# A change to a kernel

A Trainium2 kernel in raw Bass. Each change is traced through the code before it is run; then its result is given, and at the end why.

## The inputs

From the reference program:

~~~python
kernel_name = 'mk_gnn_preln_d1_gnn_r32_5e6e5a'
_drawn_inputs = setup_inputs
def setup_inputs(seed: int=0):
    np.random.seed(seed)
    _w = jnp.asarray
    def _rec_inputs():
        import jax
        import jax.numpy as jnp
        _gk = jax.random.key(seed)
        x = -0.0003713 + 1 * jax.random.normal(jax.random.fold_in(_gk, 1), (50000, 256), jnp.float32)
        src = jax.random.randint(jax.random.fold_in(_gk, 2), (25000,), 0, 50000, jnp.int32)
        dst = jnp.minimum((50000 * jax.random.uniform(jax.random.fold_in(_gk, 3), (25000,)) ** 2.0).astype(jnp.int32), 49999)
        _o = jnp.argsort(dst, stable=True)
        src = src[_o]
        dst = dst[_o]
        edge_attr_256 = -6.47781e-05 + 0.999943 * jax.random.normal(jax.random.fold_in(_gk, 12), (25000, 256), jnp.float32)
        return (x, src, dst, edge_attr_256)
    x, src, dst, edge_attr_256 = _rec_inputs()
    def _L0_gnn_setup():
        import jax, jax.numpy as jnp
        import numpy as np
        N_NODES = 50000
        N_EDGES = 25000
        DIM2 = 256
        N_TYPES = 256
        N_HEADS = 4
        TEMP = 1.0
        key = jax.random.key(seed)
        ks = jax.random.split(key, 8)
        src_embedding = jax.random.normal(ks[0], (N_NODES, DIM2), jnp.float32)
        edge_embedding = jax.random.normal(ks[1], (N_EDGES, DIM2), jnp.float32)
        src_idx = jax.random.randint(ks[2], (N_EDGES,), 0, N_NODES)
        dst_idx = jax.random.randint(ks[3], (N_EDGES,), 0, N_NODES)
        W_fc = jax.random.normal(ks[4], (N_TYPES, DIM2), jnp.float32) / np.sqrt(DIM2)
        b_fc = jnp.zeros((N_TYPES,), jnp.float32)
        Q = jax.random.normal(ks[5], (N_HEADS, N_TYPES), jnp.float32) / np.sqrt(N_TYPES)
        Wg = jax.random.normal(ks[6], (N_HEADS, N_TYPES), jnp.float32) / np.sqrt(N_TYPES)
        bg = jnp.zeros((N_HEADS,), jnp.float32)
        return {'src_embedding': src_embedding, 'edge_embedding': edge_embedding, 'W_fc': W_fc, 'b_fc': b_fc, 'Q': Q, 'Wg': Wg, 'bg': bg, 'src_idx': src_idx, 'dst_idx': dst_idx}
    _L0_gnn_all = _L0_gnn_setup()
    _L0_gnn_in = {k: v for k, v in _L0_gnn_all.items() if k in ('W_fc', 'b_fc', 'Q', 'Wg', 'bg')}
    del _L0_gnn_all
    return {'x': x, 'src': src, 'dst': dst, 'edge_attr_256': edge_attr_256, 'L0_gnn_W_fc': _L0_gnn_in['W_fc'], 'L0_gnn_b_fc': _L0_gnn_in['b_fc'], 'L0_gnn_Q': _L0_gnn_in['Q'], 'L0_gnn_Wg': _L0_gnn_in['Wg'], 'L0_gnn_bg': _L0_gnn_in['bg']}
def setup_inputs(seed=0):
    import zlib
    import numpy as np
    out = dict(_drawn_inputs(seed))
    spreads = {'L0_gnn_b_fc': (0.0, 0.737), 'L0_gnn_bg': (0.0, 0.8)}
    factors = {'L0_gnn_Q': 6.237, 'L0_gnn_Wg': 8.0}
    for name, (base, spread) in spreads.items():
        noise = np.random.default_rng([zlib.crc32(name.encode()), seed]).standard_normal(out[name].shape)
        drawn = base * np.exp(spread * noise) if base else spread * noise
        out[name] = jnp.asarray(drawn.astype(out[name].dtype))
    for name, factor in factors.items():
        out[name] = (out[name] * factor).astype(out[name].dtype)
    return out
~~~

## The kernel

This version passes the check below. Parts that the changes do not touch are left out, as marked.

~~~python
from contextlib import ExitStack
import concourse.bass as bass
from concourse import mybir
F32 = mybir.dt.float32
I32 = mybir.dt.int32
ALU = mybir.AluOpType
ACT = mybir.ActivationFunctionType
AX = mybir.AxisListType
P = 128
BIG = 1.0e30
LN_EPS = 1e-5
BODY = 16
LEAD = 7
ADD_LAG, TURN_LAG, RELU_LAG, MUL_LAG, OUT_LAG = 1, 2, 3, 4, 6
def gnn_layer(nc, x, src, dst, edge_attr, w_fc, b_fc, q_w, g_w, b_g, out):
    N, D = x.shape
    E = src.shape[0]
    T = w_fc.shape[0]
    H = q_w.shape[0]
    K = 2 * H
    C = 2 * H + 1
    KD, KT = D // P, T // P
    TILES = -(-E // P)
    LAST = E - (TILES - 1) * P
    BLK = -(-TILES // P)
    TP = BLK * P
    NODES = -(-N // P)
# ... lines 28 to 30 left out
    NT = T + K
    RING = 124
    QUADS = -(-TILES // 4)
    STAGE = 8
    SPILL = TILES - RING - STAGE
    BEHIND = 12
    TURNS_IN = (0, 1, 6)
    assert RING % 4 == 0 and SPILL % STAGE == 0 and SPILL <= RING and TILES % 4 == 0
    GROUP = 4
    GROUPS = -(-NODES // GROUP)
    STEPS = TILES + NODES - 1
    AHEAD = 12
    HALF = AHEAD // 2
    TURNS = STEPS // AHEAD
# ... lines 45 to 49 left out
    SLOTS = POS // 4
    assert STEPS % HALF and HALF % 3 == 0 and STEPS + AHEAD < 1024 and GROUPS < 128 and POS <= 16
    assert all((j * 683) >> 13 == j // POS for j in range(NODES))
    FULL = N // (GROUP * P)
    assert GROUPS == FULL + 1 and FULL % 2 == 1
    LAST_WHOLE = (N - FULL * GROUP * P) // P
    XS, YS = 4, 4
# ... lines 57 to 61 left out
    with ExitStack() as ctx:
        def sb(name, shape, dt=F32):
            return ctx.enter_context(nc.sbuf_tensor(name, shape, dt))
        def sem(name):
            return ctx.enter_context(nc.semaphore(name))
        bank = ctx.enter_context(nc.psum_tensor("bank", [P, 8, 512], F32))
        p_keep = sb("p_keep", [P, RING + STAGE, T])
        arena = sb("arena", [P, 10240])
        logits = sb("logits", [P, TP, K])
        w_all = sb("w_all", [P, KD, NT])
        bias = sb("bias", [P, NT])
        ident = sb("ident", [P, P])
        ones = sb("ones", [P, P])
        step_tile = sb("step_tile", [P, STEPS])
        rel = sb("rel", [P, STEPS])
        wgt = sb("wgt", [P, STEPS])
        dst_f = sb("dst_f", [P, BLK, P])
        idx = sb("idx", [P, TP], I32)
        spread = sb("spread", [P, AHEAD, P])
        zero = sb("zero", [P, 1])
        stats = sb("stats", [P, BODY, 6])
        mv = sb("mv", [P, BODY, 2])
        rstd = sb("rstd", [P, BODY])
# ... lines 85 to 90 stand in the diff
        node_i = sb("node_i", [P, BLK], I32)
        path = sb("path", [P, HALVES, WORDS], I32)
        path_of = path[0:1, :, :].rearrange("p t w -> p (t w)")
        few = sb("few", [P, 2 * P], I32)
        needs_of, done_of, free_of = few[0:1, :], few[32:33, :], few[64:65, :]
        o = 0
        xg = arena[:, o:o + BODY * D].rearrange("p (t d) -> p t d", d=D); o += BODY * D
        ea = arena[:, o:o + BODY * D].rearrange("p (t d) -> p t d", d=D); o += BODY * D
# ... lines 99 to 117 stand in the diff
        o = 0
        w_nat = tail[:, o:o + KT * D].rearrange("p (c d) -> p c d", c=KT); o += KT * D
        b_rep = tail[:, o:o + KT * P].rearrange("p (c e) -> p c e", c=KT); o += KT * P
        q_t = tail[:, o:o + KT * K].rearrange("p (c k) -> p c k", c=KT); o += KT * K
        qg = tail[0:K, o:o + T]; o += T
        b_col = tail[:, o:o + KT]; o += KT
        before = tail[:, o:o + BLK * STEPS].rearrange("p (b s) -> p b s", b=BLK); o += BLK * STEPS
# ... lines 125 to 133 left out
        assert o <= 32 * T, o
        src_i = p_keep[:, RING - 34, :].rearrange("p (b e) -> p b e", b=BLK).bitcast(I32)
        dst_i = p_keep[:, RING - 33, :].rearrange("p (b e) -> p b e", b=BLK).bitcast(I32)
        pads_set = sem("pads_set")
        src_in, dst_in, w_in = sem("src_in"), sem("dst_in"), sem("w_in")
# ... lines 139 to 145 stand in the diff
        dve_step, pool_step = sem("dve_step"), sem("pool_step")
        gathered = [sem(f"gathered{k}") for k in range(BODY)]
        ea_in = [sem(f"ea_in{k}") for k in range(4)]
        stats_done, mv_done = sem("stats_done"), sem("mv_done")
        std_done, rstd_done, norm_ready = sem("std_done"), sem("rstd_done"), sem("norm_ready")
# ... lines 151 to 158 stand in the diff
        p_ready, zeroed = sem("p_ready"), sem("zeroed")
        reloaded = [sem("reloaded0"), sem("reloaded1")]
        sig_done, summed = sem("sig_done"), sem("summed")
        x_in = [sem(f"x_in{k}") for k in range(XS)]
        x_pool = [sem(f"x_pool{k}") for k in range(XS)]
        stored = [sem(f"stored{k}") for k in range(YS)]
        def rows_of(t):
            return LAST if t == TILES - 1 else P
        def x_row(t):
            return p_keep[0:rows_of(t), t, :] if t < RING else xg[0:rows_of(t), t % BODY, :]
        bound_by_shape = "the slot is below RING + STAGE and the place below POS by how the table is made"
# ... lines 170 to 176 stand in the diff
                whole = (TILES - 1) * P
                sp.dma_start(tile[:, 0, :], dram[0:P * P].rearrange("(t e) -> t e", e=P)).then_inc(done_, 16)
                sp.dma_start(tile[0:TILES - 1 - P, 1, :],
# ... lines 180 to 185 stand in the diff
            with nc.allow_non_contiguous_dma(reason="one column of biases, once"):
                sp.dma_start(b_col, b_fc.rearrange("(c p) -> p c", p=P)).then_inc(w_in, 16)
            sp.dma_start(bias[:, 0:T], b_fc.rearrange("(a n) -> a n", a=1).broadcast_to([P, T])).then_inc(w_in, 16)
            sp.dma_start(bg_b[:, :], b_g.rearrange("(a n) -> a n", a=1).broadcast_to([P, H])).then_inc(w_in, 16)
            ea_rows = edge_attr[0:(TILES - 1) * P, :].rearrange("(t p) d -> p t d", p=P)
            def load_ea(quad):
                if quad >= 4:
                    sp.wait_ge(added, 4 * quad - BODY + 4)
                to = ea[:, 4 * (quad % 4):4 * (quad % 4) + 4, :]
                if quad < QUADS - 1:
                    sp.dma_start(to, ea_rows[:, 4 * quad:4 * quad + 4, :]).then_inc(ea_in[quad % 4], 16)
                else:
                    sp.dma_start(to[:, 0:3, :], ea_rows[:, 4 * quad:4 * quad + 3, :]).then_inc(ea_in[quad % 4], 16)
                    sp.dma_start(to[0:LAST, 3, :], edge_attr[(TILES - 1) * P:E, :]).then_inc(ea_in[quad % 4], 16)
# ... lines 200 to 224 left out
            sp.wait_ge(reloaded[0], 16)
            sp.sem_inc(p_ready, 4)
            with sp.Fori(1, SPILL // 8) as pair:
                reload(2 * pair, 0)
                sp.wait_ge(reloaded[1], 16 * pair)
                sp.sem_inc(p_ready, 4)
                reload(2 * pair + 1, 1)
                sp.wait_ge(reloaded[0], 16 * pair + 16)
                sp.sem_inc(p_ready, 4)
            sp.wait_ge(reloaded[1], 16 * (SPILL // 8))
            sp.sem_inc(p_ready, 4 + STAGE)
        @block.gpsimd
# ... lines 237 to 242 stand in the diff
                               pattern=[[-1, P]], channel_multiplier=1).then_inc(const_set, 1)
            pool.memset(ones[:, :], 1.0).then_inc(const_set, 1)
            pool.iota(count_i, pattern=[[1, STEPS]], base=0, channel_multiplier=0).then_inc(const_set, 1)
            pool.iota(tile_i[:, :], pattern=[[P, BLK]], base=0, channel_multiplier=1).then_inc(const_set, 1)
            pool.memset(eps[:, :], LN_EPS).then_inc(const_set, 1)
            pool.memset(zero[:, :], 0.0).then_inc(const_set, 1)
            pool.memset(path[0:1, HALVES - 1, :], GROUPS).then_inc(const_set, 1)
            pool.memset(logits[:, TILES - 1:TP, :], 0.0).then_inc(const_set, 1)
# ... lines 251 to 280 left out
            for g in range(FULL - FULL % 4, GROUPS):
                slot = g % 4
# ... lines 283 to 290 left out
                ins = pool.tensor_tensor(yout[:, slot, 0:whole, :], yout[:, slot, 0:whole, :],
                                         xin[:, slot, 0:whole, :], ALU.add)
                if g == FULL:
# ... lines 294 to 296 left out
                    ins = pool.tensor_tensor(yout[0:left, slot, whole, :], yout[0:left, slot, whole, :],
# ... lines 298 to 300 left out
        def _(act):
            def normalize(t):
# ... lines 303 to 306 left out
                nc.scalar.activation(u[0:n, t % 4, :], x_row(t), ACT.Relu, bias=negmr[0:n, m:m + 1],
                                     scale=rstd[0:n, m:m + 1]).then_inc(ln_done, 1)
# ... lines 309 to 316 left out
            def root(t):
                m = t % BODY
                act.wait_ge(mv_done, t + 4)
                nc.scalar.activation(rstd[:, m:m + 4], mv[:, m:m + 4, 1], ACT.Sqrt, bias=eps[:, 0:1]).then_inc(std_done, 1)
            act.wait_ge(const_set, 8)
            for k in range(4 - LEAD, TILES + RELU_LAG):
                if 0 <= k < TILES:
                    normalize(k)
                if 0 <= k - RELU_LAG:
# ... lines 326 to 348 stand in the diff
                              x[FULL * GROUP * P:last_row, :].rearrange("(t p) d -> p t d", p=P)
                              ).then_inc(x_in[slot], 16)
                act.dma_start(xin[0:N % P, slot, LAST_WHOLE, :], x[last_row:N, :]).then_inc(x_in[slot], 16)
            def places(z, n):
                return bank[:, 2 * z:2 * z + 2, :].rearrange("p b (h t) -> p (b h) t", h=2)[:, 0:n, :]
            def sigmoid(g, k, steps):
                act.wait_ge(stepped, steps)
                nc.scalar.activation(yout[:, k % YS, :, :], places(k % SLOTS, GROUP), ACT.Sigmoid).then_inc(sig_done, 1)
            def steps_of(three):
                word = act.value_load(done_of[:, bass.ds(three, 1)], min_val=0, max_val=(1 << 30) - 1)
                return word & 1023, (word >> 10) & 1023, word >> 20
# ... lines 360 to 367 stand in the diff
                if k >= YS:
                    act.wait_ge(stored[k % YS], 16 * (k // YS))
                sigmoid(k, k, steps[k % 3])
                act.wait_ge(sig_done, k + 1)
# ... lines 372 to 401 left out
            slot = FULL % YS
            act.wait_ge(stored[slot], 16 * (FULL // YS))
            act.wait_ge(stepped, STEPS + AHEAD)
            last = places(FULL % SLOTS, LAST_WHOLE + 1)
# ... lines 406 to 416 left out
        def _(pe):
            pe.wait_ge(const_set, 8)
            pe.wait_ge(src_f32, 1)
            for b in range(BLK):
                last = nc.tensor.transpose(bank[:, 6, b * P:(b + 1) * P], src_f[:, b, :], ident[:, :])
            last.then_inc(src_turned, 1)
            pe.wait_ge(w_in, 96)
            for c in range(KD):
                for t in range(KT):
                    last = nc.tensor.transpose(bank[:, 7, c * T + t * P:c * T + (t + 1) * P],
                                               w_nat[:, t, c * P:(c + 1) * P], ident[:, :])
            last.then_inc(w_turned, 1)
            for t in range(KT):
                last = nc.tensor.transpose(bank[:, 5, t * K:(t + 1) * K], qg[:, t * P:(t + 1) * P],
# ... lines 431 to 434 left out
            for c in range(KD + 1):
                for t in range(KT):
                    lhs = b_rep[:, t, :] if c == KD else w_nat[:, t, c * P:(c + 1) * P]
                    last = nc.tensor.matmul(bank[:, 4, c * K:(c + 1) * K], lhs, q_t[:, t, :],
                                            start=(t == 0), stop=(t == KT - 1))
            last.then_inc(wq_done, 1)
            def by_step(rows, sel, b0, done_sem):
                for n, cols in ((0, slice(0, 512)), (1, slice(512, STEPS))):
                    for b in range(BLK):
                        last = nc.tensor.matmul(bank[:, b0 + n, 0:cols.stop - cols.start], rows(b), sel[:, b, cols],
                                                start=(b == 0), stop=(b == BLK - 1))
                last.then_inc(done_sem, 1)
# ... lines 447 to 455 left out
            def turn(t):
# ... lines 457 to 460 left out
                for c in range(KD):
                    last = nc.tensor.transpose(bank[:, TURNS_IN[t % len(TURNS_IN)], c * P:c * P + n],
                                               u[0:n, t % 4, c * P:(c + 1) * P], ident[0:n, 0:n])
                last.then_inc(turned, 1)
            def multiply(t):
# ... lines 466 to 469 left out
                for c in range(KD):
                    last = nc.tensor.matmul(bank[0:n, 2 + t % 4, 0:NT], msg_t[:, t % 4, c, 0:n], w_all[:, c, :],
                                            start=(c == 0), stop=(c == KD - 1))
                last.then_inc(multiplied, 1)
# ... lines 474 to 476 left out
                if 0 <= k - MUL_LAG:
                    multiply(k - MUL_LAG)
            pe.wait_ge(p_out, TILES)
            for k in range(K):
# ... lines 481 to 510 stand in the diff
                _, words = nc.values_load_multi_w_load_instructions(
                    path_of[:, bass.ds(half * WORDS, WORDS)], engines=[mybir.EngineType.PE], min_val=0,
                    max_val=(RING + STAGE) * T, skip_runtime_bounds_check_because=bound_by_shape)
                for k in range(n):
# ... lines 515 to 531 left out
        def _(dve):
            steps = [0]
            def then(ins):
                steps[0] += 1
                ins.then_inc(dve_step, 1)
                dve.wait_ge(dve_step, steps[0])
# ... lines 538 to 552 left out
            v.tensor_copy(q_t, bank[:, 5, 0:KT * K].rearrange("p (c k) -> p c k", c=KT)).then_inc(q_t_ready, 1)
# ... lines 554 to 559 left out
            for b in range(BLK):
                v.tensor_scalar(before[:, b, :], count_f[:, :], step_of[:, b:b + 1], None, ALU.is_gt)
                v.tensor_scalar(ended[:, b, :], count_f[:, GROUP:GROUP * P + GROUP:GROUP], node_of[:, b:b + 1], None,
                                ALU.is_gt)
                ins = v.tensor_scalar(diag[:, b, :], ident[:, :], step_of[:, b:b + 1], None, ALU.mult)
            then(ins)
# ... lines 566 to 572 stand in the diff
            then(v.tensor_copy(step_tile[:, :], flat[:, 0:STEPS]))
            for b in range(BLK):
                ins = v.tensor_scalar(sel_0[:, b, :], step_tile[:, :], tile_f[:, b:b + 1], None, ALU.is_equal)
            then(ins)
            dve.sem_inc(sel_ready, 1)
# ... lines 578 to 624 left out
            def evict(t):
                n = rows_of(t)
                if t < RING:
                    to = p_keep[:, t, :]
                else:
                    slot = RING + (t - RING) % STAGE
                    to = p_keep[:, slot, :]
# ... lines 632 to 644 left out
            def invert(t):
                m, c = t % BODY, t // 4 + 1
                dve.wait_ge(std_done, c)
                v.reciprocal(rstd[:, m:m + 4], rstd[:, m:m + 4]).then_inc(rstd_done, 1)
                dve.wait_ge(rstd_done, c)
                v.scalar_tensor_tensor(negmr[:, m:m + 4], mv[:, m:m + 4, 0], -1.0, rstd[:, m:m + 4],
                                       ALU.mult, ALU.mult).then_inc(norm_ready, 1)
            for k in range(-LEAD, TILES + OUT_LAG):
# ... lines 653 to 655 left out
                    add_edge(k - ADD_LAG)
                if 0 <= k - OUT_LAG:
                    evict(k - OUT_LAG)
                if (k + LEAD) % 4 == 3 and k + LEAD < TILES:
# ... lines 660 to 786 stand in the diff
                for k in range(k0, k0 + n):
                    v.tensor_scalar(spread[:, k, :], bank[:, 7, P:2 * P], rel[:, bass.ds(s0 + k, 1)],
                                    wgt[:, bass.ds(s0 + k, 1)], ALU.is_equal, ALU.mult).then_inc(spread_ready, 1)
            def need(n):
# ... lines 791 to 797 stand in the diff
            s0 = TURNS * AHEAD
            need(2 * TURNS)
            spreads(s0, 0, HALF)
            dve.wait_ge(p_ready, TILES)
# ... lines 802 to 822 left out
~~~

## The check

Each version is built for the chip and then run in the instruction-level simulator with its race detector on. The run must end, and the outputs must be finite and agree with the reference within bounds. A version can fail by a data race, a semaphore race, a deadlock, NaN or inf, wrong values, a read of memory that it has not written, or a refusal by the build. The simulator fills memory that was never written with NaN and refuses most reads of bytes that still belong to an earlier tile.

## Change 1, to the kernel above

~~~diff
--- before.py
+++ after.py
@@ -85,6 +85,8 @@
         negmr = sb("negmr", [P, BODY])
         eps = sb("eps", [P, 1])
         bg_b = sb("bg_b", [P, H])
+        next_i = sb("next_i", [P, BLK, 2], I32)
+        next_f = sb("next_f", [P, BLK, 2])
         tile_f = sb("tile_f", [P, BLK])
         tile_i = sb("tile_i", [P, BLK], I32)
         node_of = sb("node_of", [P, BLK])
@@ -99,19 +101,55 @@
         u = arena[:, o:o + 4 * D].rearrange("p (t d) -> p t d", d=D); o += 4 * D
         msg_t = arena[:, o:o + 4 * D].rearrange("p (t c e) -> p t c e", c=KD, e=P); o += 4 * D
         assert o <= 10240
-        o = 0
         RW = BLK * P
-        val = arena[:, o:o + C * RW].rearrange("p (k e) -> p k e", k=C); o += C * RW
+        o = XS * GROUP * D
         run = arena[:, o:o + C * RW].rearrange("p (k e) -> p k e", k=C); o += C * RW
         tot = arena[:, o:o + C * RW].rearrange("p (k e) -> p k e", k=C); o += C * RW
-        flag = arena[:, o:o + 6 * RW].rearrange("p (k e) -> p k e", k=6); o += 6 * RW
-        row_b = arena[0:C, o:o + 6 * (TP + 1)].rearrange("p (k t) -> p k t", k=6); o += 6 * (TP + 1)
-        carry = arena[:, o:o + BLK * 2 * C].rearrange("p (b s k) -> p b s k", b=BLK, s=2); o += BLK * 2 * C
-        assert o <= 10240
-        row_a = logits[0:C, :, :].rearrange("p t k -> p (t k)")[:, 0:7 * (TP + 1)].rearrange("p (k t) -> p k t", k=7)
-        sel_1 = arena[:, C * RW:C * RW + BLK * STEPS].rearrange("p (b s) -> p b s", b=BLK)
-        assert BLK * STEPS <= C * RW
-        ends = tot[:, 0, 0:BLK * 2 * C].rearrange("p (b s k) -> p b s k", b=BLK, s=2)
+        joins = arena[:, o:o + RW + 1]; o += RW + 1
+        neg = arena[:, o:o + RW + 1]; o += RW + 1
+        in_first = arena[:, o:o + RW]; o += RW
+        in_last = arena[:, o:o + RW]; o += RW
+        end = arena[:, o:o + RW]; o += RW
+        def small(base, o, *dims):
+            n = 1
+            for d in dims:
+                n *= d
+            flat_ = base[:, o:o + n]
+            names = "abcd"[:len(dims)]
+            if len(dims) > 1:
+                flat_ = flat_.rearrange("p (" + " ".join(names) + ") -> p " + " ".join(names),
+                                        **{k: d for k, d in zip(names[1:], dims[1:])})
+            return flat_, o + n
+        cm, o = small(arena, o, BLK, 2)
+        one_node, o = small(arena, o, BLK)
+        wc, o = small(arena, o, BLK, 2)
+        cneg, o = small(arena, o, BLK, 2)
+        wneg, o = small(arena, o, BLK)
+        keep_cols, o = small(arena, o, BLK, 2, C)
+        far_m, o = small(arena, o, BLK, 2, H)
+        m_all, o = small(arena, o, BLK, 2, H)
+        ex, o = small(arena, o, BLK, 2, H)
+        dg, o = small(arena, o, BLK, 2)
+        mn, o = small(arena, o, BLK, 2, H)
+        mx, o = small(arena, o, BLK, 2)
+        assert o <= 10240, o
+        after_rows = logits[:, :, :].rearrange("p t k -> p (t k)")
+        top = after_rows[:, 0:H * RW].rearrange("p (k e) -> p k e", k=H)
+        o = H * RW
+        chain = after_rows[0:C, o:o + 2 * (TP + 1)].rearrange("p (s t) -> p s t", s=2)
+        chain_pads = after_rows[0:C, o:o + 2 * (TP + 1):2 * (TP + 1) - 1]; o += 2 * (TP + 1)
+        own, o = small(after_rows, o, BLK, 2, C)
+        far, o = small(after_rows, o, BLK, 2, C)
+        far_w, o = small(after_rows, o, BLK, 2, C)
+        se, o = small(after_rows, o, BLK, 2)
+        gain, o = small(after_rows, o, BLK, 2, H)
+        assert o <= TP * K, o
+        sel_1 = after_rows[:, 0:BLK * STEPS].rearrange("p (b s) -> p b s", b=BLK)
+        assert BLK * STEPS <= H * RW + 2 * (TP + 1)
+        spare = spread[:, :, :].rearrange("p k n -> p (k n)")
+        w_run = spare[:, 0:H * RW].rearrange("p (k e) -> p k e", k=H)
+        keep_neg = spare[0:C, H * RW:H * RW + 2 * TP].rearrange("p (s t) -> p s t", s=2)
+        keep_row = wgt[0:C, 0:2 * TP].rearrange("p (s t) -> p s t", s=2)
         xin = arena[:, 0:XS * GROUP * D].rearrange("p (s q d) -> p s q d", s=XS, q=GROUP)
         yout = arena[:, XS * GROUP * D:(XS + YS) * GROUP * D].rearrange("p (s q d) -> p s q d", s=YS, q=GROUP)
         tail = p_keep[:, RING - 32:RING, :].rearrange("p t d -> p (t d)")
@@ -139,7 +177,7 @@
         const_set = sem("const_set")
         src_f32, src_turned, idx_ready = sem("src_f32"), sem("src_turned"), sem("idx_ready")
         w_turned, qg_turned, q_t_ready, b_ready = sem("w_turned"), sem("qg_turned"), sem("q_t_ready"), sem("b_ready")
-        wq_done, w_ready = sem("wq_done"), sem("w_ready")
+        wq_done = sem("wq_done")
         before_ready, lo_summed, sel_ready = sem("before_ready"), sem("lo_summed"), sem("sel_ready")
         rel_summed = sem("rel_summed")
         tables_ready = sem("tables_ready")
@@ -151,8 +189,11 @@
         ln_done, added, turned, relu_done = sem("ln_done"), sem("added"), sem("turned"), sem("relu_done")
         multiplied, p_out, padded = sem("multiplied"), sem("p_out"), sem("padded")
         spilled = [sem("spilled0"), sem("spilled1")]
-        rows_turned, ends_turned, carries_ready = sem("rows_turned"), sem("ends_turned"), sem("carries_ready")
-        totals_ready, carries_turned = sem("totals_ready"), sem("carries_turned")
+        next_in = sem("next_in")
+        rows_turned, rows_read = sem("rows_turned"), sem("rows_read")
+        keep_ready, keep_turned, keep_set = sem("keep_ready"), sem("keep_turned"), sem("keep_set")
+        ends_ready, ends_turned = sem("ends_ready"), sem("ends_turned")
+        chain_ready, chain_turned = sem("chain_ready"), sem("chain_turned")
         diff_ready, exp_done = sem("diff_ready"), sem("exp_done")
         c_ready, wgt_summed, wgt_ready = sem("c_ready"), sem("wgt_summed"), sem("wgt_ready")
         spread_ready, stepped = sem("spread_ready"), sem("stepped")
@@ -170,7 +211,7 @@
         block = ctx.enter_context(nc.Block())
         @block.sync
         def _(sp):
-            sp.wait_ge(pads_set, 2)
+            sp.wait_ge(pads_set, 3)
             for half in range(2):
                 sp.sem_inc(spilled[half], 16)
             for dram, tile, done_ in ((src, src_i, src_in), (dst, dst_i, dst_in)):
@@ -180,6 +221,15 @@
                              dram[P * P:whole].rearrange("(t e) -> t e", e=P)).then_inc(done_, 16)
                 sp.dma_start(tile[TILES - 1 - P:TILES - P, 1, 0:LAST],
                              dram[whole:E].rearrange("(t e) -> t e", t=1)).then_inc(done_, 16)
+            with nc.allow_non_contiguous_dma(reason="one node for each tile, twice, once"):
+                ends_of = dst[0:(TILES - 1) * P].rearrange("(t e) -> t e", e=P)
+                sp.dma_start(next_i[1:P, 0, 0:1], ends_of[0:P - 1, P - 1:P]).then_inc(next_in, 16)
+                sp.dma_start(next_i[0:TILES - P, 1, 0:1], ends_of[P - 1:TILES - 1, P - 1:P]).then_inc(next_in, 16)
+                sp.dma_start(next_i[0:P, 0, 1:2], ends_of[1:P + 1, 0:1]).then_inc(next_in, 16)
+                sp.dma_start(next_i[0:TILES - 2 - P, 1, 1:2], ends_of[P + 1:TILES - 1, 0:1]).then_inc(next_in, 16)
+                last_tile = (TILES - 1) * P
+                sp.dma_start(next_i[TILES - 2 - P:TILES - 1 - P, 1, 1:2],
+                             dst[last_tile:last_tile + 1].rearrange("(t e) -> t e", e=1)).then_inc(next_in, 16)
             sp.dma_start(w_nat, w_fc.rearrange("(c p) d -> p c d", p=P)).then_inc(w_in, 16)
             sp.dma_start(qg[0:H, :], q_w).then_inc(w_in, 16)
             sp.dma_start(qg[H:K, :], g_w).then_inc(w_in, 16)
@@ -237,6 +287,7 @@
         def _(pool):
             pool.memset(src_i, 0).then_inc(pads_set, 1)
             pool.memset(dst_i, PAD).then_inc(pads_set, 1)
+            pool.memset(next_i[:, :, :], -1).then_inc(pads_set, 1)
             pool.memset(ident[:, :], 0.0).then_inc(pool_step, 1)
             pool.wait_ge(pool_step, 1)
             pool.affine_select(out=ident[:, :], in_=ident[:, :], compare_op=ALU.not_equal, fill=1.0, base=0,
@@ -326,23 +377,35 @@
                     relu(k - RELU_LAG)
                 if (k + LEAD) % 4 == 0 and k + LEAD - 4 < TILES:
                     root(k + LEAD - 4)
+            x_rows = x[0:FULL * GROUP * P, :].rearrange("(t p) d -> p t d", p=P)
+            def load_x(g, slot):
+                act.dma_start(xin[:, slot, :, :], x_rows[:, bass.ds(g * GROUP, GROUP), :]).then_inc(x_in[slot], 16)
+            act.wait_ge(ln_done, TILES)
+            for g in range(XS):
+                load_x(g, g)
+            act.wait_ge(keep_turned, 1)
+            turned_keep = bank[0:C, 5, :].rearrange("p (s t) -> p s t", s=2)
+            nc.scalar.activation(keep_row, turned_keep, ACT.Copy).then_inc(keep_set, 1)
+            nc.scalar.activation(keep_neg, turned_keep, ACT.Copy, scale=BIG, bias=-BIG).then_inc(keep_set, 1)
             act.wait_ge(diff_ready, 1)
-            nc.scalar.activation(val[:, 0:H, :], val[:, 0:H, :], ACT.Exp).then_inc(exp_done, 1)
+            nc.scalar.activation(w_run, w_run, ACT.Exp).then_inc(exp_done, 1)
             act.wait_ge(diff_ready, 2)
-            nc.scalar.activation(run[:, H:K, :], run[:, H:K, :], ACT.Exp).then_inc(exp_done, 1)
+            nc.scalar.activation(ex, ex, ACT.Exp).then_inc(exp_done, 1)
+            act.wait_ge(diff_ready, 3)
+            nc.scalar.activation(run[:, 0:H, :], run[:, 0:H, :], ACT.Exp).then_inc(exp_done, 1)
+            act.wait_ge(diff_ready, 4)
+            nc.scalar.activation(mn, mn, ACT.Exp).then_inc(exp_done, 1)
             def clear(z):
                 nc.scalar.activation(bank[:, 2 * z:2 * z + 2, :], zero[:, 0:1].unsqueeze(2).broadcast_to([P, 2, 512]),
                                      ACT.Copy).then_inc(zeroed, 1)
             nc.scalar.activation(eps[:, 0:1], zero[:, 0:1], ACT.Sigmoid)
+            act.wait_ge(rows_read, 1)
             for z in range(SLOTS):
                 clear(z)
             act.wait_ge(tables_ready, 1)
             act.wait_ge(wgt_ready, 1)
-            x_rows = x[0:FULL * GROUP * P, :].rearrange("(t p) d -> p t d", p=P)
             o_rows = out[0:FULL * GROUP * P, :].rearrange("(t p) d -> p t d", p=P)
             last_row = (FULL * GROUP + LAST_WHOLE) * P
-            def load_x(g, slot):
-                act.dma_start(xin[:, slot, :, :], x_rows[:, bass.ds(g * GROUP, GROUP), :]).then_inc(x_in[slot], 16)
             def load_last_x():
                 slot = FULL % XS
                 act.dma_start(xin[:, slot, 0:LAST_WHOLE, :],
@@ -360,8 +423,6 @@
             def store(g, slot):
                 act.wait_ge(summed, g + 1)
                 act.dma_start(o_rows[:, bass.ds(g * GROUP, GROUP), :], yout[:, slot, :, :]).then_inc(stored[slot], 16)
-            for g in range(XS):
-                load_x(g, g)
             for k in range(PERIOD):
                 if k % 3 == 0:
                     steps = steps_of(k // 3)
@@ -481,30 +542,38 @@
                 for b in range(BLK):
                     last = nc.tensor.transpose(bank[:, k // 2, (k % 2) * TP + b * P:(k % 2) * TP + (b + 1) * P],
                                                logits[:, b * P:(b + 1) * P, k], ident[:, :])
-            last.then_inc(rows_turned, 1)
-            def turn_ends(cols, m, count):
-                pe.wait_ge(totals_ready, count)
+                if k % H == H - 1:
+                    last.then_inc(rows_turned, 1)
+            def turn_ends(cols, m, b0):
                 for side in range(2):
                     for b in range(BLK):
-                        last = nc.tensor.transpose(bank[0:m, 5, side * TP + b * P:side * TP + (b + 1) * P],
+                        last = nc.tensor.transpose(bank[0:m, b0, side * TP + b * P:side * TP + (b + 1) * P],
                                                    cols(b, side), ident[:, :])
-                last.then_inc(ends_turned, 1)
-            def turn_carries(m, count):
-                pe.wait_ge(carries_ready, count)
+                return last
+            def turn_chain(m, count):
+                pe.wait_ge(chain_ready, count)
                 for b in range(BLK):
                     for side in range(2):
-                        o = (2 * b + side) * C
-                        last = nc.tensor.transpose(bank[:, 4, o:o + m], row_b[0:m, 3 + side, b * P:(b + 1) * P],
+                        o = 2 * P + (2 * b + side) * C
+                        last = nc.tensor.transpose(bank[:, 7, o:o + m], chain[0:m, side, b * P + side:(b + 1) * P + side],
                                                    ident[0:m, 0:m])
-                last.then_inc(carries_turned, 1)
+                last.then_inc(chain_turned, 1)
             edge_of = lambda b, side: b * P + (P - 1) * side
-            turn_ends(lambda b, side: ends[:, b, side, :], C, 1)
-            turn_ends(lambda b, side: tot[:, 0:H, edge_of(b, side)], H, 2)
-            turn_carries(H, 1)
-            turn_ends(lambda b, side: tot[:, 0:C, edge_of(b, side)], C, 3)
-            turn_carries(C, 2)
+            pe.wait_ge(keep_ready, 1)
+            turn_ends(lambda b, side: keep_cols[:, b, side, :], C, 5).then_inc(keep_turned, 1)
+            pe.wait_ge(ends_ready, 1)
+            turn_ends(lambda b, side: top[:, :, edge_of(b, side)], H, 6).then_inc(ends_turned, 1)
+            turn_chain(H, 1)
+            pe.wait_ge(ends_ready, 2)
+            turn_ends(lambda b, side: own[:, b, side, :], C, 6).then_inc(ends_turned, 1)
+            turn_chain(C, 2)
             pe.wait_ge(c_ready, 1)
-            by_step(lambda b: flag[:, 2, b * P:(b + 1) * P], sel_1, 6, wgt_summed)
+            c_of = lambda b: run[:, 8, b * P:(b + 1) * P]
+            for n, o, cols in ((7, 2 * P, slice(0, P)), (6, 0, slice(P, STEPS))):
+                for b in range(BLK):
+                    last = nc.tensor.matmul(bank[:, n, o:o + cols.stop - cols.start], c_of(b), sel_1[:, b, cols],
+                                            start=(b == 0), stop=(b == BLK - 1))
+                last.then_inc(wgt_summed, 1)
             places = bank[:, :, :].rearrange("p b n -> p (b n)")
             p_rows = p_keep[:, :, :].rearrange("p t d -> p (t d)")
             def steps(half, s0, k0, n):
@@ -566,7 +635,10 @@
             dve.sem_inc(before_ready, 1)
             dve.wait_ge(wq_done, 1)
             v.tensor_copy(w_all[:, :, T:NT], bank[:, 4, 0:KD * K].rearrange("p (c k) -> p c k", c=KD))
-            v.tensor_copy(bias[:, T:NT], bank[:, 4, KD * K:(KD + 1) * K]).then_inc(w_ready, 1)
+            then(v.tensor_copy(bias[:, T:NT], bank[:, 4, KD * K:(KD + 1) * K]))
+            then(v.tensor_tensor(bias[:, T + H:NT], bias[:, T + H:NT], bg_b[:, :], ALU.add))
+            dve.wait_ge(next_in, 80)
+            v.tensor_copy(next_f[:, :, :], next_i[:, :, :])
             dve.wait_ge(lo_summed, 1)
             flat = bank[:, :, :].rearrange("p b n -> p (b n)")
             v.tensor_copy(bank[:, 7, P:2 * P], count_f[:, 0:P])
@@ -660,127 +732,139 @@
                     collect(k + LEAD - 3)
                 if (k + LEAD) % 4 == 1 and 0 <= k + LEAD - 5 < TILES:
                     invert(k + LEAD - 5)
-            same, same_next, end, in_first, in_last, neg = (flag[:, n, :] for n in range(6))
-            per_blk = lambda a: a.rearrange("p (b e) -> p b e", b=BLK)
-            dst_rows = dst_f[:, :, :].rearrange("p b e -> p (b e)")
             dve.wait_ge(turned, TILES)
             dve.wait_ge(multiplied, TILES)
-            v.memset(same, 0.0)
-            then(v.memset(same_next, 0.0))
-            v.tensor_tensor(per_blk(same)[:, :, 1:P], dst_f[:, :, 1:P], dst_f[:, :, 0:P - 1], ALU.is_equal)
-            then(v.tensor_tensor(per_blk(same_next)[:, :, 0:P - 1], dst_f[:, :, 1:P], dst_f[:, :, 0:P - 1],
-                                 ALU.is_equal))
+            same, same_next = joins[:, 0:RW], joins[:, 1:RW + 1]
+            neg_same, neg_next = neg[:, 0:RW], neg[:, 1:RW + 1]
+            per_blk = lambda a: a.rearrange("p (b e) -> p b e", b=BLK)
+            row = lambda k: bank[:, k // 2, (k % 2) * RW:(k % 2 + 1) * RW]
+            at_ends = lambda a, k: a.rearrange("p k (b e) -> p b e k", b=BLK)[:, :, 0:P:P - 1, 0:k]
+            for_b = lambda a: a.unsqueeze(2).broadcast_to([P, BLK, 2])
+            for_k = lambda a, k: a.unsqueeze(3).broadcast_to([P, BLK, 2, k])
+            swap = lambda a: a[:, :, ::-1, :]
+            v.memset(joins[:, 0:RW + 1:P], 0.0)
+            then(v.tensor_tensor(per_blk(same)[:, :, 1:P], dst_f[:, :, 1:P], dst_f[:, :, 0:P - 1], ALU.is_equal))
+            v.memset(tot[:, 0, :], 1.0)
+            v.tensor_scalar(neg, joins, 1.0, BIG, ALU.subtract, ALU.mult)
+            v.tensor_tensor(cm, next_f[:, :, :], dst_f[:, :, 0:P:P - 1], ALU.is_equal)
+            then(v.tensor_tensor(one_node, dst_f[:, :, 0], dst_f[:, :, P - 1], ALU.is_equal))
+            then(v.tensor_tensor(wc, cm, for_b(one_node), ALU.mult))
+            v.tensor_copy(keep_cols, for_k(wc, C)).then_inc(keep_ready, 1)
+            dve.wait_ge(rows_turned, 1)
+            for n in range(H):
+                ins = v.tensor_tensor_scan(w_run[:, n, :], neg_same, row(n), 0.0, ALU.add, ALU.max)
+            then(ins)
+            dve.wait_ge(rows_turned, 2)
+            for n in range(H):
+                ins = v.tensor_tensor_scan(top[:, n, ::-1], neg_next[:, ::-1], w_run[:, n, ::-1], -BIG,
+                                           ALU.add, ALU.max)
+            then(ins)
+            dve.sem_inc(ends_ready, 1)
+            v.tensor_tensor(w_run, bank[:, 0:2, :].rearrange("p b (k e) -> p (b k) e", k=2), top, ALU.subtract
+                            ).then_inc(diff_ready, 1)
+            for n in range(H, K):
+                v.tensor_tensor_scan(run[:, n, :], same, row(n), 0.0, ALU.mult, ALU.add)
+            v.tensor_tensor_scan(run[:, K, :], same, tot[:, 0, :], 0.0, ALU.mult, ALU.add).then_inc(rows_read, 1)
+            v.tensor_scalar(cneg, cm, 1.0, BIG, ALU.subtract, ALU.mult)
+            v.tensor_scalar(wneg, one_node, 1.0, BIG, ALU.subtract, ALU.mult)
             v.tensor_scalar(end, same_next, -1.0, 1.0, ALU.mult, ALU.add)
-            v.tensor_scalar(neg, same, 1.0, BIG, ALU.subtract, ALU.mult)
+            def link(k, keeps, pad, ops, count):
+                dve.wait_ge(ends_turned, count)
+                ends = bank[0:k, 6, :].rearrange("p (s t) -> p s t", s=2)
+                v.memset(chain_pads, pad)
+                v.tensor_tensor_scan(chain[0:k, 0, 1:TP + 1], keeps[0:k, 0, :], ends[:, 1, :], pad, *ops)
+                then(v.tensor_tensor_scan(chain[0:k, 1, 0:TP][:, ::-1], keeps[0:k, 1, ::-1], ends[:, 0, ::-1], pad, *ops))
+                dve.sem_inc(chain_ready, 1)
+            from_far = bank[:, 7, 2 * P:2 * P + BLK * 2 * C].rearrange("p (b s k) -> p b s k", b=BLK, s=2)
+            dve.wait_ge(keep_set, 2)
+            link(H, keep_neg, -BIG, (ALU.add, ALU.max), 1)
+            dve.wait_ge(exp_done, 1)
+            for n in range(H):
+                ins = v.tensor_tensor_scan(run[:, n, :], same, w_run[:, n, :], 0.0, ALU.mult, ALU.add)
+            then(ins)
+            then(v.tensor_tensor(run, run, end.unsqueeze(1).broadcast_to([P, C, RW]), ALU.mult))
+            dve.wait_ge(chain_turned, 1)
+            own_top = at_ends(top, H)
+            then(v.tensor_tensor(far_m, from_far[:, :, :, 0:H], for_k(cneg, H), ALU.add))
+            v.tensor_tensor(m_all, own_top, far_m, ALU.max)
+            then(v.tensor_tensor(ex, swap(far_m), for_k(for_b(wneg), H), ALU.add))
+            then(v.tensor_tensor(m_all, m_all, ex, ALU.max))
+            v.tensor_tensor(ex, own_top, m_all, ALU.subtract).then_inc(diff_ready, 1)
+            for n in range(C):
+                ins = v.tensor_tensor_scan(tot[:, n, ::-1], same_next[:, ::-1], run[:, n, ::-1], 0.0,
+                                           ALU.mult, ALU.add)
+            then(ins)
+            dve.wait_ge(exp_done, 2)
+            own_tot = at_ends(tot, C)
+            v.tensor_tensor(own[:, :, :, 0:H], own_tot[:, :, :, 0:H], ex, ALU.mult)
+            then(v.tensor_copy(own[:, :, :, H:C], own_tot[:, :, :, H:C]))
+            dve.sem_inc(ends_ready, 1)
+            over_h = lambda a: a.unsqueeze(1).broadcast_to([P, H, RW])
+            deg = run[:, 8, :]
+            then(v.tensor_scalar(deg, tot[:, K, :], 1.0, None, ALU.max))
+            then(v.reciprocal(deg, deg))
+            then(v.tensor_tensor(run[:, 0:H, :], tot[:, H:K, :], over_h(deg), ALU.mult))
+            link(C, keep_row, 0.0, (ALU.mult, ALU.add), 2)
+            then(v.tensor_tensor(run[:, 4:6, :], run[:, 0:2, :], run[:, 2:4, :], ALU.max))
+            then(v.tensor_tensor(run[:, 4, :], run[:, 4, :], run[:, 5, :], ALU.max))
+            v.tensor_tensor(run[:, 0:H, :], run[:, 0:H, :], over_h(run[:, 4, :]), ALU.subtract).then_inc(diff_ready, 1)
+            dve.wait_ge(chain_turned, 2)
+            flat3 = lambda a: a.rearrange("p b s k -> p (b s) k")
+            flat2 = lambda a: a.rearrange("p b s -> p (b s)")
+            mine = own
+            then(v.tensor_tensor(far, from_far, for_k(cm, C), ALU.mult))
+            v.tensor_tensor(mine, mine, far, ALU.add)
+            then(v.tensor_tensor(far_w, swap(far), for_k(for_b(one_node), C), ALU.mult))
+            then(v.tensor_tensor(mine, mine, far_w, ALU.add))
+            then(v.tensor_scalar(dg, mine[:, :, :, K], 1.0, None, ALU.max))
+            then(v.reciprocal(flat2(dg), flat2(dg)))
+            then(v.tensor_tensor(mn, mine[:, :, :, H:K], for_k(dg, H), ALU.mult))
+            then(v.tensor_reduce(flat2(mx), flat3(mn), AX.X, ALU.max))
+            v.tensor_tensor(mn, mn, for_k(mx, H), ALU.subtract).then_inc(diff_ready, 1)
+            sums, total = tot[:, 0:H, :], run[:, 8, :]
+            pair = lambda a: a.rearrange("p (g k) e -> p g k e", g=2)
+            then(v.tensor_scalar(sums, sums, 1e-9, None, ALU.max))
+            then(v.tensor_tensor(tot[:, 4:6, :], pair(sums)[:, :, 0, :], pair(sums)[:, :, 1, :], ALU.mult))
+            v.tensor_tensor(tot[:, 6, :], tot[:, 4, :], tot[:, 5, :], ALU.mult)
             for b in range(BLK):
-                sl = slice(b * P, (b + 1) * P)
-                v.tensor_scalar(in_first[:, sl], dst_f[:, b, :], dst_f[:, b, 0:1], None, ALU.is_equal)
-                v.tensor_scalar(in_last[:, sl], dst_f[:, b, :], dst_f[:, b, P - 1:P], None, ALU.is_equal)
-                for side in range(2):
-                    c = (P - 1) * side
-                    ins = v.tensor_copy(ends[:, b, side, :], dst_f[:, b, c:c + 1].broadcast_to([P, C]))
-            then(ins)
-            dve.sem_inc(totals_ready, 1)
-            v.memset(val[:, 2 * H, :], 1.0)
-            dve.wait_ge(rows_turned, 1)
-            for g in range(K // 2):
-                ins = v.tensor_copy(val[:, 2 * g:2 * g + 2, :], bank[:, g, :].rearrange("p (k e) -> p k e", k=2))
-            then(ins)
-            first_d, last_d, cont, whole_t, fwd_keep, bwd_keep, first_v = (row_a[:, n, :] for n in range(7))
-            last_v, keep, give, from_left, from_right, cneg = (row_b[:, n, :] for n in range(6))
-            dve.wait_ge(ends_turned, 1)
-            v.tensor_copy(first_d[:, 0:TP], bank[0:C, 5, 0:TP])
-            v.memset(cont, 0.0)
-            v.memset(fwd_keep, 0.0)
-            v.memset(bwd_keep, 0.0)
-            then(v.tensor_copy(last_d[:, 0:TP], bank[0:C, 5, TP:2 * TP]))
-            v.tensor_tensor(cont[:, 1:TP], first_d[:, 1:TP], last_d[:, 0:TP - 1], ALU.is_equal)
-            then(v.tensor_tensor(whole_t[:, 0:TP], first_d[:, 0:TP], last_d[:, 0:TP], ALU.is_equal))
-            v.tensor_tensor(fwd_keep[:, 1:TP], cont[:, 1:TP], whole_t[:, 0:TP - 1], ALU.mult)
-            v.tensor_tensor(bwd_keep[:, 0:TP - 1], cont[:, 1:TP], whole_t[:, 1:TP], ALU.mult)
-            then(v.tensor_scalar(cneg, cont, 1.0, BIG, ALU.subtract, ALU.mult))
-            def over_edges(k, ops, data0):
-                for n in range(k):
-                    ins = v.tensor_tensor_scan(run[:, n, :], data0, val[:, n, :], 0.0, *ops)
+                v.tensor_scalar(sel_1[:, b, :], step_tile[:, :], tile_f[:, b:b + 1], None, ALU.is_equal)
+            dve.wait_ge(exp_done, 3)
+            eg = run[:, 0:H, :]
+            v.tensor_tensor(run[:, 4:8, :], w_run, eg, ALU.mult)
+            then(v.tensor_tensor(tot[:, 7:9, :], run[:, 0:2, :], run[:, 2:4, :], ALU.add))
+            v.tensor_tensor(tot[:, 7, :], tot[:, 7, :], tot[:, 8, :], ALU.add)
+            then(v.tensor_tensor(pair(run[:, 4:8, :]), pair(run[:, 4:8, :]), pair(sums)[:, :, ::-1, :], ALU.mult))
+            dve.wait_ge(exp_done, 4)
+            then(v.tensor_reduce(flat2(se), flat3(mn), AX.X, ALU.add))
+            then(v.tensor_scalar(far[:, :, :, 0:H], mine[:, :, :, 0:H], 1e-9, None, ALU.max))
+            then(v.tensor_tensor(far_m, far[:, :, :, 0:H], for_k(se, H), ALU.mult))
+            v.reciprocal(far_m.rearrange("p b s k -> p (b s k)"), far_m.rearrange("p b s k -> p (b s k)"))
+            then(v.tensor_tensor(m_all, mn, ex, ALU.mult))
+            v.tensor_tensor(gain, m_all, far_m, ALU.mult)
+            then(v.tensor_tensor(tot[:, 6, :], tot[:, 6, :], tot[:, 7, :], ALU.mult))
+            v.reciprocal(tot[:, 6, :], tot[:, 6, :])
+            then(v.tensor_tensor(run[:, 0:2, :], pair(run[:, 4:8, :])[:, :, 0, :], pair(run[:, 4:8, :])[:, :, 1, :], ALU.add))
+            then(v.tensor_tensor(run[:, 2:4, :], run[:, 0:2, :], tot[:, 5:3:-1, :], ALU.mult))
+            v.tensor_tensor(total, run[:, 2, :], run[:, 3, :], ALU.add)
+            by_end = lambda b, side: run[:, 4 + side, b * P:(b + 1) * P]
+            for h in range(H):
+                for b in range(BLK):
+                    for side in range(2):
+                        w_of, g_of = w_run[:, h, b * P:(b + 1) * P], gain[:, b, side, h:h + 1]
+                        if h == 0:
+                            ins = v.tensor_scalar(by_end(b, side), w_of, g_of, None, ALU.mult)
+                        else:
+                            ins = v.scalar_tensor_tensor(by_end(b, side), w_of, g_of, by_end(b, side), ALU.mult, ALU.add)
                 then(ins)
-                then(v.tensor_tensor(run[:, 0:k, :], run[:, 0:k, :], end.unsqueeze(1).broadcast_to([P, k, RW]),
-                                     ALU.mult))
-                for n in range(k):
-                    ins = v.tensor_tensor_scan(tot[:, n, ::-1], same_next[:, ::-1], run[:, n, ::-1], 0.0,
-                                               ALU.mult, ALU.add)
-                then(ins)
-                dve.sem_inc(totals_ready, 1)
-            def over_tiles(k, ops, is_max, count):
-                dve.wait_ge(ends_turned, count + 1)
-                v.tensor_copy(first_v[0:k, 0:TP], bank[0:k, 5, 0:TP])
-                then(v.tensor_copy(last_v[0:k, 0:TP], bank[0:k, 5, TP:2 * TP]))
-                for side in range(2):
-                    r = slice(0, k)
-                    here = slice(1, TP) if side == 0 else slice(0, TP - 1)
-                    there = slice(0, TP - 1) if side == 0 else slice(1, TP)
-                    keeps = (fwd_keep, bwd_keep)[side]
-                    gives = (last_v, first_v)[side]
-                    to = (from_left, from_right)[side]
-                    then(v.memset(give[r, 0:TP], -BIG if is_max else 0.0))
-                    then(v.tensor_tensor(give[r, here], cont[r, 1:TP], gives[r, there], ALU.mult))
-                    if is_max:
-                        then(v.tensor_tensor(give[r, here], give[r, here], cneg[r, 1:TP], ALU.add))
-                        then(v.tensor_scalar(keep[r, 0:TP], keeps[r, 0:TP], 1.0, BIG, ALU.subtract, ALU.mult))
-                        d0 = keep[r, 0:TP]
-                    else:
-                        d0 = keeps[r, 0:TP]
-                    back = slice(None, None, -1 if side else 1)
-                    then(v.tensor_tensor_scan(to[r, 0:TP][:, back], d0[:, back], give[r, 0:TP][:, back],
-                                              -BIG if is_max else 0.0, *ops))
-                dve.sem_inc(carries_ready, 1)
-                dve.wait_ge(carries_turned, count)
-                then(v.tensor_copy(carry[:, :, :, 0:k], bank[:, 4, 0:BLK * 2 * C].rearrange(
-                    "p (b s k) -> p b s k", b=BLK, s=2)[:, :, :, 0:k]))
-                for side in range(2):
-                    mask = (in_first, in_last)[side]
-                    if is_max:
-                        then(v.tensor_scalar(neg, mask, 1.0, BIG, ALU.subtract, ALU.mult))
-                        mask = neg
-                    for n in range(k):
-                        for b in range(BLK):
-                            sl = slice(b * P, (b + 1) * P)
-                            ins = v.scalar_tensor_tensor(tot[:, n, sl], mask[:, sl], carry[:, b, side, n:n + 1],
-                                                         tot[:, n, sl], ALU.add if is_max else ALU.mult,
-                                                         ALU.max if is_max else ALU.add)
-                    then(ins)
-            over_edges(H, (ALU.add, ALU.max), neg)
-            over_tiles(H, (ALU.add, ALU.max), True, 1)
-            v.tensor_tensor(val[:, 0:H, :], val[:, 0:H, :], tot[:, 0:H, :], ALU.subtract).then_inc(diff_ready, 1)
-            dve.wait_ge(exp_done, 1)
-            over_edges(C, (ALU.mult, ALU.add), same)
-            over_tiles(C, (ALU.mult, ALU.add), False, 2)
-            over_h = lambda a: a.unsqueeze(1).broadcast_to([P, H, RW])
-            then(v.tensor_scalar(run[:, 2 * H, :], tot[:, 2 * H, :], 1.0, None, ALU.max))
-            then(v.reciprocal(run[:, 2 * H, :], run[:, 2 * H, :]))
-            then(v.tensor_tensor(run[:, H:K, :], tot[:, H:K, :], over_h(run[:, 2 * H, :]), ALU.mult))
-            for h in range(H):
-                ins = v.tensor_scalar(run[:, H + h, :], run[:, H + h, :], bg_b[:, h:h + 1], None, ALU.add)
-            then(ins)
-            then(v.tensor_tensor(run[:, 0:2, :], run[:, H:H + 2, :], run[:, H + 2:K, :], ALU.max))
-            then(v.tensor_tensor(run[:, 0, :], run[:, 0, :], run[:, 1, :], ALU.max))
-            v.tensor_tensor(run[:, H:K, :], run[:, H:K, :], over_h(run[:, 0, :]), ALU.subtract).then_inc(diff_ready, 1)
-            then(v.tensor_scalar(tot[:, 0:H, :], tot[:, 0:H, :], 1e-9, None, ALU.max))
-            then(v.reciprocal(tot[:, 0:H, :], tot[:, 0:H, :]))
-            then(v.tensor_tensor(tot[:, 0:H, :], tot[:, 0:H, :], val[:, 0:H, :], ALU.mult))
-            dve.wait_ge(exp_done, 2)
-            v.tensor_tensor(tot[:, 0:H, :], tot[:, 0:H, :], run[:, H:K, :], ALU.mult)
-            then(v.tensor_tensor(run[:, 0:2, :], run[:, H:H + 2, :], run[:, H + 2:K, :], ALU.add))
-            then(v.tensor_tensor(run[:, 0, :], run[:, 0, :], run[:, 1, :], ALU.add))
-            then(v.reciprocal(run[:, 0, :], run[:, 0, :]))
-            then(v.tensor_tensor(tot[:, 0:2, :], tot[:, 0:2, :], tot[:, 2:4, :], ALU.add))
-            then(v.tensor_tensor(tot[:, 0, :], tot[:, 0, :], tot[:, 1, :], ALU.add))
-            then(v.tensor_tensor(flag[:, 2, :], tot[:, 0, :], run[:, 0, :], ALU.mult))
             for b in range(BLK):
-                ins = v.tensor_scalar(sel_1[:, b, :], step_tile[:, :], tile_f[:, b:b + 1], None, ALU.is_equal)
-            then(ins)
+                v.tensor_scalar(in_first[:, b * P:(b + 1) * P], dst_f[:, b, :], dst_f[:, b, 0:1], None, ALU.is_equal)
+                v.tensor_scalar(in_last[:, b * P:(b + 1) * P], dst_f[:, b, :], dst_f[:, b, P - 1:P], None, ALU.is_equal)
+            then(v.tensor_tensor(total, total, tot[:, 6, :], ALU.mult))
+            then(v.copy_predicated(total, in_last.bitcast(I32), run[:, 5, :]))
+            then(v.copy_predicated(total, in_first.bitcast(I32), run[:, 4, :]))
             dve.sem_inc(c_ready, 1)
             dve.wait_ge(wgt_summed, 1)
-            then(v.tensor_copy(wgt[:, :], flat[:, 6 * 512:6 * 512 + STEPS]))
+            then(v.tensor_copy(wgt[:, 0:P], bank[:, 7, 2 * P:3 * P]))
             dve.sem_inc(wgt_ready, 1)
             def spreads(s0, k0, n):
                 dve.wait_ge(stepped, s0 + k0 + n)
@@ -791,7 +875,12 @@
                 word = dve.value_load(needs_of[:, bass.ds(n, 1)], min_val=257, max_val=(1 << 15) - 1)
                 dve.wait_ge(p_ready, word & 255)
                 dve.wait_ge(zeroed, word >> 8)
-            with dve.Fori(0, TURNS) as turn:
+            for h in range(2):
+                need(h)
+                spreads(0, h * HALF, HALF)
+            dve.wait_ge(wgt_summed, 2)
+            then(v.tensor_copy(wgt[:, P:STEPS], bank[:, 6, 0:STEPS - P]))
+            with dve.Fori(1, TURNS) as turn:
                 for h in range(2):
                     need(2 * turn + h)
                     spreads(turn * AHEAD, h * HALF, HALF)
~~~

### Trace

1. Hunks in order.
   - `next_i`, `next_f` are new, 16 B each per partition.
   - The arena is laid out again from column 4096. `logits` gets `top`, `chain`, `own`, `far`, `far_w`, `se`, `gain`, `sel_1`. `spread` gets `w_run` and `keep_neg`; `wgt` gets `keep_row`.
   - `w_ready` and three others go; `next_in`, `rows_read` and the keep, ends and chain semaphores come.
   - SP waits `pads_set` 3 and issues five small loads. Pool fills `next_i` with -1.
   - ACT loads x early, copies the keeps, does four Exps, and clears after `rows_read`.
   - PE uses bank 5 (keeps), bank 6 (ends) and bank 7 from column 256 (carries), then splits the weight matmuls over banks 7 and 6.
   - DVE folds `bg_b` into `bias`, has a new softmax body, and peels spread trip 0.

2. Sizes: TILES=196, LAST=40, BLK=2, TP=RW=256, K=8, C=9, STEPS=586. Arena: 4096, run to 6400, tot to 8704, joins 8961, neg 9218, masks 9986, small ones to 10110, below 10240. `logits` columns: top 1024, chain 1538, own to gain 1666, below 2048. `sel_1` needs 1172. `spread` is 1024+512=1536, exact. `keep_row` takes 512 of 586. The new tensors hold 32 B more data per partition; the total cannot be formed from the printed lines.

3. `next_i` loads. Previous-last: partitions 1..127 from tiles 0..126, then 68 rows from tiles 127..194. Next-first: 128 rows from tiles 1..128, then 66 rows from 129..194, then partition 66 from `dst[24960]`, the start of tile 195. Each lands beside the right tile. Unwritten places hold -1 from Pool, ordered by `pads_set` 3. Five increments of 16 make the 80 that DVE awaits.

4. Is `bg_b` loaded when DVE adds it? PE's `pe.wait_ge(w_in, 96)` covers all six weight loads, and DVE passes `wq_done` after it. A mean of (g + bg) equals mean + bg, so the fold keeps the value. No printed line waits on `w_ready`. The `then` calls and `sel_ready` follow the `w_all` write; the PE wait before multiply is left out.

5. Early `load_x` writes arena 0..4095, where xg was. Could a statistics read still be open? `ln_done` 196 means every normalize finished, each after `mv_done` and the rstd chain, hence after DVE's reads. The new scratch starts at 4096, so the loads and DVE do not meet. DVE's scratch over ea, u and msg_t follows `turned` and `multiplied` at TILES.

6. Rows. PE signals after k=3 (banks 0, 1) and k=7 (banks 2, 3). DVE at count 1 reads only banks 0 and 1. `top` overwrites logits only after count 2, when all transposes have read it. Joins 0, 128 and 256 are zero and the rest compared, so `neg` is -BIG at tile edges. Forward scan: first element max(0-BIG, row)=row. The backward scan spreads the segment maximum. Both have at most one PSUM input.

7. Does ACT's clear of banks 0 to 5 hit a DVE read? `rows_read` rides on the count scan, after the scans of banks 2, 3 and the subtraction from banks 0, 1. Bank 5 is read by ACT itself before. Bank 4's last evict precedes `p_out`. Closed.

8. Keeps. `wc` = edge match times one-node; PE turns it into bank 5 after `keep_ready`; ACT's Copy writes 0/1 and keep*BIG-BIG, exactly 0 or -BIG; `keep_set` 2 is awaited before link. `spread` and `wgt` have no earlier printed user.

9. Chain. The side-0 scan writes 1..256 and side 1 writes 0..255 reversed; the pads are flat 0 and 513, which the slice of step 513 names. PE reads side 0 at b*128 and side 1 at b*128+1: tile 0 left gets the pad, tile 255 right gets column 256. The second memset of the pads follows `chain_turned` 1. The second `turn_ends` into bank 6 follows `ends_ready` 2, issued after DVE read the first ends. First pass writes four columns per place and DVE reads exactly `0:H`.

10. Bank 7: columns 128..255 hold the count row that spreads reads. Carries take 256..291 and weights 256..383, so data does not overlap; the Trainium skill's PSUM page says `first_mm` clears bits, not data. Do PE writes coincide with DVE on bank 7? DVE reads carries only after `chain_turned` 1 or 2, and bank 7 again after `wgt_summed` 1, when PE is on bank 6. Bank 6 is read only after `wgt_summed` 2.

11. Cross-engine cycle? DVE: keep_ready, ends_ready 1, diff 1, then waits keep_set, ends_turned 1. ACT needs keep_turned, then diffs 1 to 4 in that order; DVE issues diff 2 before exp 2, diffs 3 and 4 before exps 3 and 4. PE takes keep, ends 1, chain 1, ends 2, chain 2, c in the same order. DVE sends `ends_ready` 2 before link 2. No cycle.

12. Same-engine reads after writes; the Trainium skill's Vector page warns that the DRAIN does not make them safe. `mine` += far is followed by a `then` before reuse; reciprocal of far_m is followed by `then(m_all)` before gain; tot[6] and its reciprocal, `total`, `in_first` and `in_last` all have a completed `then` between. `w_run` is untouched by DVE between diff 1 and exp 1.

13. Values. m_all takes own, near-side and, for a one-node tile, other-side maxima, so all tiles of a node share one scale. Interior weight: run[4:8] times partner sums, times tot[5:3:-1] (s2s3, s0s1), over s0s1s2s3 times the exp sum: correct. Interior sums are at least 1, and a hottest node near 112 edges keeps the product far from overflow. Ends: w_run * exp(g)*ex/(sum*se), chosen by `copy_predicated` with 1.0 bits as int32, nonzero. Missing carries are -2e30, finite, and only enter max.

14. Hazards over reused memory: `sel_1` covers top and part of chain, after `chain_turned` 2, and ends at 1172, below own at 1538. `c_of` lies in run, later yout; ACT's first sigmoid waits `stepped`, which PE raises after both weight groups in its order. `keep_row` is last read in link 2, before wgt is written. Trip 0 needs wgt 0..11 only; columns 128 on are copied before trip 1. Trip 1 needs `stepped` 18 as before.

15. Legality: every compute operand has three free dims or fewer after merging, starts at partition 0, fp32 in PSUM; 458 columns fit a bank. Negative slices are already used by scans.

16. Forecast: no printed line gives a fault. The riskiest access is the clearing of banks 0 to 5 early and the weight write in bank 7; `rows_read` and the `wgt_summed` waits close them. What remains is a left-out use of a removed name and builder strictness. The expectation is a pass.

Verdict before the run: it passes the check (chance of passing: 80 in 100).

### Result

The version passed the check. It also gave the right result on a Trainium2 chip.

## Why change 1 passed

A near version failed with a data race:

~~~text
PsumBankConflict: PSUM bank conflict (core 0): DVE READ(bank) and the earlier PE WRITE(bank) both use PSUM bank 6, partitions 0-31, and nothing orders them: the earlier instruction is PE instruction #850 and engine DVE is only synchronized with PE instructions through #848.
Prior Instruction I-4830 :  PE Matmult out=[dt.float32@bank_set+3200:[[4096, 128], [1, 384]]] in=[dt.float32@logits_set+714:[[2048, 128], [1, 384]], dt.float32@arena_set+6272:[[10240, 128], [1, 128]]] start_tensor_calc=False stop_tensor_calc=True tile_size=(128, 128) tile_position=(0, 0) 
[cut]
~~~

From that version to this one:

~~~diff
--- before.py
+++ after.py
@@ -570,12 +570,9 @@
             pe.wait_ge(c_ready, 1)
             c_of = lambda b: run[:, 8, b * P:(b + 1) * P]
-            for b in range(BLK):
-                last = nc.tensor.matmul(bank[:, 6, 0:P], c_of(b), sel_1[:, b, 0:P], start=(b == 0), stop=(b == BLK - 1))
-            last.then_inc(wgt_summed, 1)
-            for n, cols in ((6, slice(P, 512)), (7, slice(512, STEPS))):
+            for n, o, cols in ((7, 2 * P, slice(0, P)), (6, 0, slice(P, STEPS))):
                 for b in range(BLK):
-                    last = nc.tensor.matmul(bank[:, n, cols.start % 512:cols.stop - 512 * (n - 6)], c_of(b),
-                                            sel_1[:, b, cols], start=(b == 0), stop=(b == BLK - 1))
-            last.then_inc(wgt_summed, 1)
+                    last = nc.tensor.matmul(bank[:, n, o:o + cols.stop - cols.start], c_of(b), sel_1[:, b, cols],
+                                            start=(b == 0), stop=(b == BLK - 1))
+                last.then_inc(wgt_summed, 1)
             places = bank[:, :, :].rearrange("p b n -> p (b n)")
             p_rows = p_keep[:, :, :].rearrange("p t d -> p (t d)")
@@ -868,5 +865,5 @@
             dve.sem_inc(c_ready, 1)
             dve.wait_ge(wgt_summed, 1)
-            then(v.tensor_copy(wgt[:, 0:P], flat[:, 6 * 512:6 * 512 + P]))
+            then(v.tensor_copy(wgt[:, 0:P], bank[:, 7, 2 * P:3 * P]))
             dve.sem_inc(wgt_ready, 1)
             def spreads(s0, k0, n):
@@ -883,5 +880,5 @@
                 spreads(0, h * HALF, HALF)
             dve.wait_ge(wgt_summed, 2)
-            then(v.tensor_copy(wgt[:, P:STEPS], flat[:, 6 * 512 + P:6 * 512 + STEPS]))
+            then(v.tensor_copy(wgt[:, P:STEPS], bank[:, 6, 0:STEPS - P]))
             with dve.Fori(1, TURNS) as turn:
                 for h in range(2):
~~~

The most fragile place is the overlap introduced when DVE starts on the first 128 weights while PE still computes the rest. PE now writes columns 0 to 127 of the weights to bank 7, at 256 to 383, and raises `wgt_summed`. It then writes the other 458 to bank 6 and raises it again. After count 1 DVE copies `bank[:, 7, 2 * P:3 * P]`, and its first spreads also read only bank 7. Bank 6 is read after `dve.wait_ge(wgt_summed, 2)`.

The near version put the first 128 in bank 6 and then wrote `slice(P, 512)` to the same bank. Its message names that write: offset 3200 is 6*512 + 128, with 384 columns and `stop_tensor_calc=True`. DVE was synchronized only through PE #848, and the write is #850. The DVE read is likely `flat[:, 6 * 512:6 * 512 + P]`, since the message prints only `READ(bank)`.

The columns were disjoint, so the data did not overlap. The rule is the PSUM page's: two engines on one bank and quadrant must be ordered, whatever the columns. The message applies it. By that page a real overlap raises `PSUM_COLLISION` and can spoil the read; the near version on a chip was not run. The passing version gave the right result on a chip.

The trace in hindsight. The forecast was right. Step 10 decided it: it asked whether PE writes coincide with DVE on bank 7, and closed that with PE being on bank 6 after `wgt_summed` 1 and bank 6 being read only after `wgt_summed` 2.

Step 13 is false in "Missing carries are -2e30". Only the padded outer ends give -1e30 + -1e30. At other unmatched edges the chain holds a real value, so `far_m` is about -1e30, and `ex` can reach about -3e30 after `wneg`. All are finite, so the conclusion stands.

Step 7 rested on the left-out evict lines for "Bank 4's last evict precedes `p_out`", and step 4 left the multiply wait open. The pass settles both for the simulator, along with the left-out use of a removed name and the builder doubts of step 16.

To carry over. When a PE result is split so that another engine may read the first part early, check which PSUM bank the next PE writes use, since disjoint columns of one bank do not separate the two engines.
